# A change to a kernel

A Trainium2 kernel in raw Bass. Each change is traced through the code before it is run; then its result is given, and at the end why.

## The inputs

From the reference program:

~~~python
kernel_name = 'mk_decoder_postln_d2_seqx_r8_93bd35'
~~~

The reference program's inputs, by name, type and shape:

~~~text
x: float32 [32, 100, 256]
ctx_2048: float32 [32, 1444, 256]
mask_BxS2_bk0: bool [32, 1444]
L0_attn_ln_g: float32 [256]
L0_attn_ln_b: float32 [256]
L0_attn_Wq: float32 [256, 256]
L0_attn_bq: float32 [256]
L0_attn_Wk: float32 [256, 256]
L0_attn_bk: float32 [256]
L0_attn_Wv: float32 [256, 256]
L0_attn_bv: float32 [256]
L0_attn_Wo: float32 [256, 256]
L0_attn_bo: float32 [256]
L0_ffn_Wg: float32 [8, 256, 256]
L0_ffn_Wu: float32 [8, 256, 256]
L0_ffn_Wd: float32 [8, 256, 256]
L0_ffn_Wr: float32 [256, 8]
L0_ffn_temperature: float32 [1]
L1_attn_wq: float32 [256, 256]
L1_attn_bq: float32 [256]
L1_attn_wk: float32 [256, 256]
L1_attn_bk: float32 [256]
L1_attn_wv: float32 [256, 256]
L1_attn_bv: float32 [256]
L1_attn_wp: float32 [256, 256]
L1_attn_bp: float32 [256]
L1_ffn_w_gate: int8 [256, 1024]
L1_ffn_w_up: int8 [256, 1024]
L1_ffn_w_down: int8 [1024, 256]
L1_ffn_s_gate: float32 [1024]
L1_ffn_s_up: float32 [1024]
L1_ffn_s_down: float32 [256]
~~~

## The kernel

This version passes the check below. Parts that the changes do not touch are left out, as marked.

~~~python
import concourse.bass as bass
from concourse import mybir
from contextlib import ExitStack
F32 = mybir.dt.float32
BF16 = mybir.dt.bfloat16
U8 = mybir.dt.uint8
I8 = mybir.dt.int8
ALU = mybir.AluOpType
ACT = mybir.ActivationFunctionType
AX = mybir.AxisListType
BATCH, SEQ, DIM, HEADS = 32, 100, 256, 16
HD = DIM // HEADS
KD = DIM // 128
HPB = 128 // HD
CTX = 1444
# ... lines 16 to 19 left out
BANK = 512
# ... lines 21 to 25 left out
    def sbuf(self, name, shape, dt=F32):
        return self.stack.enter_context(self.nc.sbuf_tensor(f"{self.prefix}_{name}", shape, dt))
    def psum(self, name, shape, dt=F32):
        return self.stack.enter_context(self.nc.psum_tensor(f"{self.prefix}_{name}", shape, dt))
    def sem(self, name):
        sem = self.nc.alloc_semaphore(f"{self.prefix}_{name}")
        self.sems.append(sem)
        return sem
# ... lines 34 to 37 left out
def after(engine, sem, count):
    if not isinstance(count, int) or count > 0:
        engine.wait_ge(sem, count)
class Chain:
    def __init__(self, engine, sem):
        self.engine, self.sem, self.origin, self.n = engine, sem, 0, 0
# ... lines 44 to 49 left out
def self_attention_pass(nc, prefix, x_tokens, x_dram, ident, minus_half, wq, bq, wk, bk, wv, bv, wo, bo, ln_g, ln_b):
    pre_norm = ln_g is not None
    with ExitStack() as stack:
        mem = Memory(nc, stack, prefix)
# ... lines 54 to 85 left out
        score_ps = mem.psum("score_ps", [128, 4, BANK])
# ... lines 87 to 102 left out
        attended, mixed_ready = mem.sem("attended"), mem.sem("mixed_ready")
        mixed_turned, mixed_t_ready = mem.sem("mixed_turned"), mem.sem("mixed_t_ready")
        projected, x_bias_ready = mem.sem("projected"), mem.sem("x_bias_ready")
        summed_done, var_ready, rstd_ready, x_new = (mem.sem("summed_done"), mem.sem("var_ready"),
                                                     mem.sem("rstd_ready"), mem.sem("x_new"))
# ... lines 108 to 111 left out
        with nc.Block() as block:
# ... lines 113 to 130 left out
            def _(pool):
# ... lines 132 to 151 left out
                def residual_bias(i):
                    after(pool, summed_done, i)
# ... lines 154 to 159 left out
                def values(i):
                    pool.wait_ge(v_copied, i + 1)
                    after(pool, attended, i)
# ... lines 163 to 165 left out
                def step(i, back=True, ahead=True):
                    if back:
                        residual_bias(i - 2)
                    if ahead:
                        norm_power(i + 1)
                    if back:
                        final_power(i - 2)
                    values(i)
                norm_power(0)
                step(0, back=False)
                step(1, back=False)
                with pool.Fori(2, BATCH - 1) as i:
# ... lines 178 to 183 left out
            def _(act):
# ... lines 185 to 196 left out
                def turned_copy(i, t):
                    act.wait_ge(turned, TURNS * i + t + 1)
                    if t == 0:
                        after(act, attended, i)
# ... lines 201 to 207 left out
                def step(i):
                    queries(i)
                    values_copy(i)
                    turned_copy(i - 1, 0)
                    turned_copy(i - 1, 1)
                    exponentials(i)
# ... lines 214 to 217 left out
                with act.Fori(2, BATCH) as i:
# ... lines 219 to 222 left out
            def _(pe):
# ... lines 224 to 231 left out
                def project(i):
                    pe.wait_ge(xt_ready, i + 1)
                    after(pe, turned_copied, TURNS * (i - 1) if not isinstance(i, int) or i >= 1 else 0)
# ... lines 235 to 246 left out
                def scores(i):
# ... lines 248 to 250 left out
                    for b in range(4):
                        k, half = b // 2, b % 2
                        nc.tensor.matmul(score_ps[0:SEQ, b, 0:4 * SEQ], q_t[:, k, :],
                                         k_heads[:, k, 4 * half:4 * half + 4, :], start=True, stop=False)
                        last = nc.tensor.matmul(score_ps[0:SEQ, b, 0:4 * SEQ], ident_bf[0:SEQ, 0:SEQ], causal[:, :],
                                                start=False, stop=True)
                    last.then_inc(scores_done, 1)
                def turn_probs(i, t):
                    if t == 0:
                        pe.wait_ge(probs_ready, i + 1)
                        pe.wait_ge(v_copied, BATCH if isinstance(i, int) and i == BATCH - 1 else i + 2)
                    else:
                        pe.wait_ge(turned_copied, TURNS * i + t)
                    for h in range(HT):
                        last = nc.tensor.transpose(turn_ps[0:SEQ, h // 4, (h % 4) * SEQ:(h % 4 + 1) * SEQ],
                                                   probs[:, HT * t + h, :], ident[0:SEQ, 0:SEQ])
                    last.then_inc(turned, 1)
                def attend(i):
                    pe.wait_ge(turned_copied, TURNS * (i + 1))
                    pe.wait_ge(v_ready, i + 1)
                    after(pe, summed_done, i)
                    for h in range(HEADS):
                        last = nc.tensor.matmul(out_ps[0:SEQ, (HD + 1) * h:(HD + 1) * (h + 1)], probs_t[:, h, :],
                                                v_ones[:, h, :], start=True, stop=True)
                    last.then_inc(attended, 1)
# ... lines 276 to 287 left out
                def step(i, back=True, ahead=True):
                    project(i)
                    if back:
                        turn_mixed(i - 2)
                    scores(i)
                    if back:
                        project_out(i - 2)
                    turn_probs(i - 1, 0)
                    if ahead:
                        turn_x(i + 1)
                    turn_probs(i - 1, 1)
                    attend(i - 1)
# ... lines 300 to 303 left out
                step(1, back=False)
                with pe.Fori(2, BATCH - 1) as i:
# ... lines 306 to 309 left out
                turn_probs(BATCH - 1, 0)
                turn_probs(BATCH - 1, 1)
                attend(BATCH - 1)
# ... lines 313 to 315 left out
            def _(dve):
# ... lines 317 to 344 left out
                def keys(i):
# ... lines 346 to 355 left out
                def shift_scores(i):
                    dve.wait_ge(scores_done, i + 1)
                    view = score_ps[0:SEQ, :, 0:4 * SEQ].rearrange("q b (h k) -> q b h k", h=4)
# ... lines 359 to 364 left out
                def normalize(i):
                    dve.wait_ge(attended, i + 1)
# ... lines 367 to 377 left out
                def residual_norm(i):
                    dve.wait_ge(projected, i + 1)
                    dve.wait_ge(x_bias_ready, i + 1)
                    nc.vector.tensor_tensor(out=summed[:, :], in0=out_ps[0:SEQ, 0:DIM], in1=x_bias[:, :],
                                            op=ALU.add).then_inc(summed_done, 1)
                    dve.wait_ge(summed_done, i + 1)
                    nc.vector.bn_stats(stats[:, :], summed[:, :])
                    dve.drain()
                    chain(nc.vector.bn_aggr(mean_var[:, :], stats[:, :]))
                    nc.vector.tensor_scalar_add(var_eps[:, :], mean_var[:, 1:2], LN_EPS).then_inc(var_ready, 1)
                    dve.wait_ge(rstd_ready, i + 1)
                    nc.vector.tensor_scalar(x_tokens[:, i, :], summed[:, :], mean_var[:, 0:1], rstd[:, 0:1],
                                            ALU.subtract, ALU.mult).then_inc(x_new, 1)
                def links_before(i):
                    first = isinstance(i, int) and i == 1
                    return NORM_LINKS * (i + 1) + i + (i - 1) + (0 if first else i - 2)
                def step(i, back=True, ahead=True):
                    chain.begin(links_before(i))
                    keys(i)
                    if back:
                        mixed_copy(i - 2)
                    if ahead:
                        norm_before(i + 1)
                    shift_scores(i)
                    if back:
                        residual_norm(i - 2)
                    if ahead:
                        x_turned(i + 1)
                    normalize(i - 1)
                    assert chain.n == 2 + (1 if back else 0) + (NORM_LINKS if ahead else 0)
# ... lines 408 to 410 left out
                keys(0)
# ... lines 412 to 414 left out
                step(1, back=False)
                with dve.Fori(2, BATCH - 1) as i:
# ... lines 417 to 420 left out
                residual_norm(BATCH - 2)
                normalize(BATCH - 1)
                mixed_copy(BATCH - 1)
                residual_norm(BATCH - 1)
                dve.wait_ge(x_new, BATCH)
def load_pass(nc, prefix, x_tokens, source):
    with ExitStack() as stack:
        mem = Memory(nc, stack, prefix)
# ... lines 429 to 437 left out
        mem = Memory(nc, stack, prefix)
# ... lines 439 to 447 left out
        mem = Memory(nc, stack, "const")
# ... lines 449 to 458 left out
def experts_pass(nc, x_tokens, ident, minus_half, wg, wu, wd, wr, temperature):
# ... lines 460 to 466 left out
    with ExitStack() as stack:
        mem = Memory(nc, stack, "moe")
# ... lines 469 to 502 left out
        var_ready, rstd_ready, x_new = mem.sem("var_ready"), mem.sem("rstd_ready"), mem.sem("x_new")
        temp_ready, rows_ready = mem.sem("temp_ready"), mem.sem("rows_ready")
        WEIGHTS = 16 * 5
        with nc.Block() as block:
# ... lines 507 to 515 left out
            def _(pool):
# ... lines 517 to 521 left out
                with pool.Fori(0, GROUPS) as g:
# ... lines 523 to 527 left out
            def _(act):
# ... lines 529 to 538 left out
                def step(g):
                    act.wait_ge(logits_done, g + 1)
                    nc.scalar.activation(tanh_z[:, :, :],
                                         xt_ps[0:SEQ, 0, TOK:TOK + GROUP * EXPERTS].rearrange("s (r e) -> s r e", r=GROUP),
                                         ACT.Tanh, scale=half_inv_temp[:, 0:1]).then_inc(router_tanh, 1)
                    gate_tanh(g, 0)
                    act.wait_ge(distance_ready, g + 1)
                    nc.scalar.activation(narrow[:, :, :], dist[:, :, :], ACT.Exp, scale=-1.0 / 0.1)
                    nc.scalar.activation(wide[:, :, :], dist[:, :, :], ACT.Exp, scale=-1.0 / 0.3).then_inc(router_exp, 1)
                    for u in range(1, UNITS):
                        gate_tanh(g, u)
                step(0)
                with act.Fori(1, GROUPS) as g:
                    step(g)
            @block.tensor
            def _(pe):
# ... lines 555 to 600 left out
                with pe.Fori(1, GROUPS) as g:
                    step(g)
            @block.vector
            def _(dve):
# ... lines 605 to 676 left out
                def layer_norm(g):
# ... lines 678 to 689 left out
                    last.then_inc(x_new, 1)
                def step(g):
                    chain.begin(1 + g * LINKS)
                    gather_rows(g)
                    dve.wait_ge(xt_done, g + 1)
                    after(dve, gate_up_done, UNITS * g)
                    nc.vector.tensor_copy(x_t[:, :, :], xt_ps[:, :, 0:TOK]).then_inc(xt_ready, 1)
                    distances(g)
                    hidden(g, 0)
                    route(g)
                    hidden(g, 1)
                    for e in range(1, EXPERTS):
                        for f in range(FT):
                            hidden(g, FT * e + f)
                        add_expert(g, e - 1)
                    add_expert(g, EXPERTS - 1)
                    layer_norm(g)
                    assert chain.n == LINKS
                step(0)
                with dve.Fori(1, GROUPS) as g:
                    step(g)
                dve.wait_ge(x_new, GROUPS)
def quantized_ffn_pass(nc, x_tokens, ident, minus_half, w_gate, w_up, w_down, s_gate, s_up, s_down):
# ... lines 713 to 715 left out
    with ExitStack() as stack:
        mem = Memory(nc, stack, "qffn")
        packed = mem.sbuf("packed", [128, KD, INTER // 4], mybir.dt.int32)
        packed_up = mem.sbuf("packed_up", [128, KD, INTER // 4], mybir.dt.int32)
        packed_down = mem.sbuf("packed_down", [128, FT, DIM // 4], mybir.dt.int32)
# ... lines 721 to 747 left out
        var_ready, rstd_ready, x_new = mem.sem("var_ready"), mem.sem("rstd_ready"), mem.sem("x_new")
        WEIGHTS = 16 * 6
        with nc.Block() as block:
# ... lines 751 to 761 left out
            def _(pool):
                with pool.Fori(0, GROUPS) as g:
# ... lines 764 to 768 left out
            def _(act):
# ... lines 770 to 780 left out
                def step(g):
                    for u in range(FT):
                        gate_tanh(g, u)
                step(0)
                with act.Fori(1, GROUPS) as g:
                    step(g)
            @block.tensor
            def _(pe):
# ... lines 789 to 819 left out
                with pe.Fori(1, GROUPS) as g:
                    step(g)
            @block.vector
            def _(dve):
# ... lines 824 to 842 left out
                def step(g):
# ... lines 844 to 870 left out
                    last.then_inc(x_new, 1)
                    assert chain.n == LINKS
                step(0)
                with dve.Fori(1, GROUPS) as g:
                    step(g)
                dve.wait_ge(x_new, GROUPS)
TILES = 12
TILE = 120
LAST = CTX - (TILES - 1) * TILE
FOUR = 4
CHUNKS = TILES // FOUR
def tile_rows(t):
    return LAST if t == TILES - 1 else TILE
def chunk_columns(c):
    return c * FOUR * TILE, sum(tile_rows(t) for t in range(FOUR * c, FOUR * c + FOUR))
def load_context(engine, destination, ctx_row, arrived):
    body = (TILES - 1) * TILE
    engine.dma_start(destination[0:TILE, 0:TILES - 1, :],
                     ctx_row[0:body].rearrange("(p t) d -> p t d", t=TILES - 1)).then_inc(arrived, 16)
    engine.dma_start(destination[0:LAST, TILES - 1, :], ctx_row[body:CTX]).then_inc(arrived, 16)
# ... lines 891 to 905 stand in the diff
        part_max = mem.sbuf("part_max", [SEQ, 2])
        row_max = mem.sbuf("row_max", [SEQ, 1])
        neg_max = mem.sbuf("neg_max", [SEQ, 1])
        any_key = mem.sbuf("any_key", [SEQ, 1])
        part_sum = mem.sbuf("part_sum", [SEQ, 2])
        inv_sum = mem.sbuf("inv_sum", [SEQ, 1])
        factor = mem.sbuf("factor", [SEQ, 1])
        summed = mem.sbuf("summed", [SEQ, DIM])
        stats = mem.sbuf("stats", [SEQ, 6])
        mean_var = mem.sbuf("mean_var", [SEQ, 2])
        var_eps = mem.sbuf("var_eps", [SEQ, 1])
        rstd = mem.sbuf("rstd", [SEQ, 1])
        turn_ps = mem.psum("turn_ps", [128, 2, BANK])
# ... lines 919 to 926 stand in the diff
        copied_dve, copied_act = mem.sem("copied_dve"), mem.sem("copied_act")
        scores_done, max_ready, probs_ready = mem.sem("scores_done"), mem.sem("max_ready"), mem.sem("probs_ready")
        probs_turned, probs_copied, attended = mem.sem("probs_turned"), mem.sem("probs_copied"), mem.sem("attended")
        summed_done, var_ready, rstd_ready, x_new = (mem.sem("summed_done"), mem.sem("var_ready"),
                                                     mem.sem("rstd_ready"), mem.sem("x_new"))
        DVE_TURNS, ACT_TURNS = (TURNS + 1) // 2, TURNS // 2
        def turn_bank(p, u):
            return turn_ps[:, (TURNS * p + u) % 2, :]
        def previous_copied(engine, b, u):
            back = u - 2
            row = b if back >= 0 else b - 1
            back %= TURNS
            if back % 2 == 0:
# ... lines 940 to 976 stand in the diff
                    act.wait_ge(turned, TURNS * b + u + 1)
                    if u == 1:
# ... lines 979 to 985 stand in the diff
                    after(act, probs_turned, CHUNKS * b)
                    body = 2 * FOUR * TILE
                    nc.scalar.activation(probs[:, 0:body].rearrange("q (c k) -> q c k", c=2),
                                         score_ps[0:SEQ, 0:2, 0:FOUR * TILE], ACT.Exp, bias=neg_max[:, 0:1],
                                         scale=SCALE, accum_out=part_sum[:, 0:1])
                    nc.scalar.activation(probs[:, body:CTX], score_ps[0:SEQ, 2, 0:CTX - body], ACT.Exp,
                                         bias=neg_max[:, 0:1], scale=SCALE,
                                         accum_out=part_sum[:, 1:2]).then_inc(probs_ready, 1)
                def probs_copy(b, p, c):
                    act.wait_ge(probs_turned, CHUNKS * b + c + 1)
                    if c == 0:
                        after(act, attended, b)
                    bank = probs_ps[:, (CHUNKS * p + c) % 2, :]
                    full = FOUR if c < CHUNKS - 1 else FOUR - 1
                    last = nc.scalar.activation(probs_t[0:TILE, FOUR * c:FOUR * c + full, :],
                                                bank[0:TILE, 0:full * SEQ].rearrange("k (t q) -> k t q", t=full), ACT.Copy)
                    if full < FOUR:
                        last = nc.scalar.activation(probs_t[0:LAST, TILES - 1, :], bank[0:LAST, full * SEQ:FOUR * SEQ],
                                                    ACT.Copy)
                    last.then_inc(probs_copied, 1)
                def step(b, p):
# ... lines 1007 to 1023 stand in the diff
                def turn(b, p, j, u):
                    if u == 0:
                        pe.wait_ge(x_row_ready, b + 1)
                    if u == 1:
                        pe.wait_ge(keys_in[p], 32 * (j + 1))
                    previous_copied(pe, b, u)
                    bank = turn_bank(p, u)
                    if u == 0:
                        for k in range(KD):
                            last = nc.tensor.transpose(bank[:, k * SEQ:(k + 1) * SEQ],
                                                       x_row[p][:, k * 128:(k + 1) * 128], ident[0:SEQ, 0:SEQ])
                    else:
                        k, c = (u - 1) // CHUNKS, (u - 1) % CHUNKS
                        for n in range(FOUR):
                            t = FOUR * c + n
                            rows = tile_rows(t)
                            last = nc.tensor.transpose(bank[:, n * TILE:n * TILE + rows],
                                                       keys[p][0:rows, t, k * 128:(k + 1) * 128], ident[0:rows, 0:rows])
                    last.then_inc(turned, 1)
                def scores(b, p):
                    pe.wait_ge(mask_ready, b + 1)
                    pe.wait_ge(copied_dve, DVE_TURNS * (b + 1))
                    pe.wait_ge(copied_act, ACT_TURNS * (b + 1))
# ... lines 1047 to 1057 stand in the diff
                        pe.wait_ge(probs_ready, b + 1)
                    after(pe, probs_copied, CHUNKS * b + c - 1 if not isinstance(b, int) or CHUNKS * b + c >= 1 else 0)
                    bank = probs_ps[:, (CHUNKS * p + c) % 2, :]
                    for n in range(FOUR):
                        t = FOUR * c + n
                        rows = tile_rows(t)
                        last = nc.tensor.transpose(bank[0:rows, n * SEQ:(n + 1) * SEQ],
                                                   probs[:, t * TILE:t * TILE + rows], ident[0:SEQ, 0:SEQ])
                    last.then_inc(probs_turned, 1)
                def attend(b, p):
                    pe.wait_ge(probs_copied, CHUNKS * (b + 1))
                    after(pe, summed_done, b)
                    for t in range(TILES):
                        rows = tile_rows(t)
                        last = nc.tensor.matmul(out_ps[0:SEQ, 0:DIM], probs_t[0:rows, t, :], keys[p][0:rows, t, :],
                                                start=(t == 0), stop=(t == TILES - 1))
                    last.then_inc(attended, 1)
                def step(b, p, j):
# ... lines 1076 to 1094 stand in the diff
                FRONT_LINKS, BACK_LINKS = 2, 4
                def turn_copy(b, p, u):
                    dve.wait_ge(turned, TURNS * b + u + 1)
                    if u <= 2:
                        after(dve, scores_done, b)
                    bank = turn_bank(p, u)
                    if u == 0:
                        last = nc.vector.tensor_copy(x_t[:, :, :], bank[:, 0:KD * SEQ].rearrange("p (k s) -> p k s", k=KD))
# ... lines 1103 to 1109 stand in the diff
                    after(dve, scores_done, b - 1 if not isinstance(b, int) or b >= 1 else 0)
# ... lines 1111 to 1119 stand in the diff
                    after(dve, probs_ready, b)
                    nc.vector.tensor_reduce(part_max[:, 0:1], score_ps[0:SEQ, 0:2, 0:FOUR * TILE], AX.XY, ALU.max)
                    chain(nc.vector.tensor_reduce(part_max[:, 1:2], score_ps[0:SEQ, 2, 0:CTX - 2 * FOUR * TILE], AX.X, ALU.max))
                    chain(nc.vector.tensor_tensor(out=row_max[:, :], in0=part_max[:, 0:1], in1=part_max[:, 1:2], op=ALU.max))
                    nc.vector.tensor_scalar(neg_max[:, :], row_max[:, :], -SCALE, None, ALU.mult).then_inc(max_ready, 1)
                def sums(b):
                    dve.wait_ge(probs_ready, b + 1)
                    nc.vector.tensor_scalar(any_key[:, :], row_max[:, :], HIDDEN / 2, None, ALU.is_gt)
                    chain(nc.vector.tensor_tensor(out=inv_sum[:, :], in0=part_sum[:, 0:1], in1=part_sum[:, 1:2], op=ALU.add))
                    chain(nc.vector.reciprocal(inv_sum[:, :], inv_sum[:, :]))
# ... lines 1130 to 1135 stand in the diff
                    nc.vector.bn_stats(stats[:, :], summed[:, :])
# ... lines 1137 to 1167 stand in the diff
    PARTS_K = (0, 1, 2, 0, 1, 0)
    STACK = len(PARTS_Q) * HD
    ROWS = STACK + 3
    SCALE = float(HD) ** -0.5
    HIDDEN_SCORE = -10000.0
    REACH = CTX - SEQ - (TILES - 1) * TILE
    FOUR_Q = FOUR * SEQ
    VALUE = HD + 1
    KEY_UNITS = KD * CHUNKS
    HH = HEADS // 2
    MAX_CHUNK = 482
    HIDES_AT = (TILES - 1) * TILE - (CHUNKS - 1) * MAX_CHUNK
    NEG_ROW = STACK
    FULL = 128
    KEY_COLUMNS = (TILES - 1) * TILE + FULL
# ... lines 1183 to 1188 left out
    def unit_plan(b):
        kept = UNITS
        if isinstance(b, int) and b < 2:
            kept = [x for x in kept if x[0] != "out" and (b > 0 or x != ("neg", 3, 1))]
        if isinstance(b, int) and b == LAST_ROW:
            kept = [x for x in kept if x[0] in ("out", "hidden", "neg") or x == ("query", 4, 1)]
        return [(kind, s, n, at) for at, (kind, s, n) in enumerate(kept)]
    def units_of(b):
        return len(unit_plan(b))
    parts_dram = nc.dram_tensor("key_parts", (2, KD, 3, 128, CTX), BF16, kind="Internal").ap()
    with ExitStack() as stack:
        mem = Memory(nc, stack, "cross")
        keys = [mem.sbuf(f"keys{p}", [LAST, TILES, DIM]) for p in range(2)]
        values = [mem.sbuf(f"values{p}", [LAST, TILES, VALUE_COLUMNS]) for p in range(2)]
        parts = mem.sbuf("parts", [128, 3, KD, CTX], BF16)
        rest = mem.sbuf("rest", [128, 2, FOUR * TILE + LAST - TILE])
# ... lines 1205 to 1217 left out
        probs = mem.sbuf("probs", [LAST, 2, CHUNKS, FOUR_Q])
# ... lines 1219 to 1229 left out
        hides = mem.sbuf("hides", [LAST, SEQ])
        hides_bf = mem.sbuf("hides_bf", [LAST, SEQ], BF16)
# ... lines 1232 to 1239 left out
        keys_in = [mem.sem(f"keys_in{p}") for p in range(2)]
# ... lines 1241 to 1258 left out
        def number(x):
            return isinstance(x, int)
        def rows_before(n, back):
            return max(n - back, 0) if number(n) else n - back
# ... lines 1263 to 1272 left out
        with nc.Block() as block:
            @block.sync
            def _(sp):
                def load_keys(n, p):
# ... lines 1277 to 1279 left out
                    load_context(sp, keys[p], ctx[n], keys_in[p])
# ... lines 1281 to 1289 left out
                def stack_keys(n, p, j, k):
# ... lines 1291 to 1296 left out
                    for block_row, part in enumerate(PARTS_K):
                        sp.dma_start(key_op[p][HD * block_row:HD * (block_row + 1), HH * k:HH * (k + 1), 0:CTX],
# ... lines 1299 to 1302 left out
                def step(b, p, j):
                    prepare = not number(b) or b < LAST_ROW
                    if not number(b) or b >= 2:
                        store(b - 2)
                    if not number(b) or b >= 1:
                        load_residual(b - 1)
                    if prepare:
                        load_queries(b + 1)
                    if not number(b) or b + 2 <= LAST_ROW:
                        load_keys(b + 2, p)
                    if prepare:
                        write_parts(b + 1, 1 - p, 0)
                        write_parts(b + 1, 1 - p, 1)
                        stack_keys(b + 1, 1 - p, j + p, 0)
                    if prepare:
                        stack_keys(b + 1, 1 - p, j + p, 1)
# ... lines 1319 to 1326 left out
                with sp.Fori(1, BATCH // 2 - 1) as j:
# ... lines 1328 to 1336 left out
            def _(pool):
# ... lines 1338 to 1350 left out
                for p in range(2):
                    chain(nc.gpsimd.memset(values[p][:, :, :], 1.0))
                    chain(nc.gpsimd.memset(key_op[p][STACK:ROWS, :, 0:CTX], 1.0))
                    chain(nc.gpsimd.memset(key_op[p][:, :, CTX:KEY_COLUMNS], 1.0))
# ... lines 1355 to 1362 left out
                def copy_values(b, p, j):
                    pool.wait_ge(keys_in[p], 32 * (j + 1))
                    after(pool, applied, HEADS * rows_before(b, 1))
                    plain(head_values(p)[0:TILE, 0:TILES - 1, :, 0:HD],
                          keys[p][0:TILE, 0:TILES - 1, :].rearrange("k t (h e) -> k t h e", h=HEADS))
                    plain(head_values(p)[:, TILES - 1, :, 0:HD],
                          keys[p][:, TILES - 1, :].rearrange("k (h e) -> k h e", h=HEADS)).then_inc(values_ready, 1)
                def low_parts(n, u, before):
                    k, c = u // CHUNKS, u % CHUNKS
                    at, width = chunk_columns(c)
                    pool.wait_ge(turn_free, before + 1)
                    chain(plain(parts[:, 1, k, at:at + width], rest[:, u % 2, 0:width]))
                    nc.gpsimd.tensor_tensor(out=parts[:, 2, k, at:at + width], in0=rest[:, u % 2, 0:width],
                                            in1=parts[:, 1, k, at:at + width], op=ALU.subtract).then_inc(low_ready, 1)
# ... lines 1377 to 1392 left out
                def step(b, p, j):
                    copy_values(b, p, j)
                    if not number(b) or b >= 2:
                        power(b - 2)
                    for kind, s, n, at in unit_plan(b):
                        if kind == "key":
                            low_parts(b + 1, n, first_unit(b) + at)
                        if kind == "key" and n == 1:
                            split_queries(b + 1)
# ... lines 1402 to 1413 left out
                with pool.Fori(1, BATCH // 2 - 1) as j:
# ... lines 1415 to 1421 left out
            def _(act):
                act.wait_ge(consts_ready, CONSTS)
                def hi_part(n, p, j, u):
                    k, c = u // CHUNKS, u % CHUNKS
                    at, width = chunk_columns(c)
# ... lines 1427 to 1429 left out
                    nc.scalar.activation(parts[:, 0, k, at:at + width], turn_ps[:, 0:width], ACT.Copy).then_inc(hi_ready, 1)
# ... lines 1431 to 1437 left out
                def neg_copy(r, p, half):
                    act.wait_ge(neg_turned, 2 * r + half + 1)
                    at = slice(HH * half, HH * (half + 1))
                    nc.scalar.activation(query_op[p][NEG_ROW:ROWS, at, :],
# ... lines 1442 to 1453 left out
                def exponentials(r, h):
# ... lines 1455 to 1459 left out
                    nc.scalar.activation(probs[:, h % 2, :, :], prob_ps[0:LAST, :, 0:FOUR_Q], ACT.Exp,
# ... lines 1461 to 1465 left out
                def step(b, p, j):
                    plan = {s: (kind, n) for kind, s, n, _ in unit_plan(b)}
                    if not number(b) or b >= 2:
                        copy_out(b - 2)
                    for s in range(HEADS):
                        if not number(b) or b >= 1:
                            exponentials(b - 1, s)
                        kind, n = plan.get(s, (None, 0))
                        if kind == "key":
                            hi_part(b + 1, 1 - p, j + p, n)
                        if kind == "hidden":
                            hidden_values(b, p)
                        if kind == "query":
                            query_copy(b if n == 1 else b + 1, p if n == 1 else 1 - p, n)
                        if kind == "neg":
                            neg_copy(b - n, 1 - p if n == 1 else p, n)
                        if s == 4 and (not number(b) or b >= 1):
                            hidden_probability(b - 1, 1 - p)
# ... lines 1484 to 1488 left out
                with act.Fori(1, BATCH // 2 - 1) as j:
# ... lines 1490 to 1501 left out
            def _(pe):
                pe.wait_ge(consts_ready, CONSTS)
                def turn_keys(n, p, j, u, before):
                    k, c = u // CHUNKS, u % CHUNKS
                    if u == 0:
                        pe.wait_ge(keys_in[p], 32 * (j + 1))
                    after(pe, turn_free, before)
                    for i in range(FOUR):
                        t = FOUR * c + i
                        rows = tile_rows(t)
                        last = nc.tensor.transpose(turn_ps[:, i * TILE:i * TILE + rows],
                                                   keys[p][0:rows, t, k * 128:(k + 1) * 128], ident[0:rows, 0:rows])
                    last.then_inc(key_turned, 1)
                def turn_queries(n, half, before):
                    pe.wait_ge(q_parts_ready, n + 1)
                    pe.wait_ge(turn_free, before)
                    bank = turn_ps[:, :].bitcast(BF16)
                    for i in range(HH):
                        last = nc.tensor.transpose(bank[0:STACK, i * SEQ:(i + 1) * SEQ],
# ... lines 1521 to 1523 left out
                def sum_hidden(b, p, before):
                    pe.wait_ge(values_ready, b + 1)
                    pe.wait_ge(turn_free, before)
                    nc.tensor.matmul(turn_ps[0:SEQ, 0:HEADS * VALUE], hides[:, :],
                                     values[p][:, TILES - 1, 0:HEADS * VALUE],
                                     start=True, stop=True).then_inc(hidden_turned, 1)
                def turn_neg(r, half, before):
                    pe.wait_ge(neg_parts_ready, 2 * r + half + 1)
                    pe.wait_ge(turn_free, before)
                    bank = turn_ps[:, :].bitcast(BF16)
                    for i in range(HH):
                        last = nc.tensor.transpose(bank[NEG_ROW:ROWS, i * SEQ:(i + 1) * SEQ],
                                                   neg_parts[:, HH * half + i, :], ident_bf[0:SEQ, 0:SEQ])
                    last.then_inc(neg_turned, 1)
                def head_scores(p, h):
                    for t in range(TILES):
                        target = prob_ps[0:FULL, t // FOUR, (t % FOUR) * SEQ:(t % FOUR + 1) * SEQ]
                        if t == TILES - 1:
                            nc.tensor.matmul(target, ident_bf[0:LAST, 0:FULL], hides_bf[:, :], start=True, stop=False)
                        last = nc.tensor.matmul(target, key_op[p][:, h, t * TILE:t * TILE + FULL],
                                                query_op[p][:, h, :], start=(t < TILES - 1), stop=True)
# ... lines 1545 to 1576 left out
                def apply(r, p, h):
# ... lines 1578 to 1581 left out
                    for t in range(TILES):
                        rows = tile_rows(t)
                        last = nc.tensor.matmul(out_ps[OUT_ROWS * i:OUT_ROWS * (i + 1), SEQ * g:SEQ * (g + 1)],
                                                values[p][0:rows, t, VALUE * h:VALUE * h + OUT_ROWS],
                                                probs[0:rows, h % 2, t // FOUR, (t % FOUR) * SEQ:(t % FOUR + 1) * SEQ],
                                                start=(t == 0), stop=(t == TILES - 1))
                    last.then_inc(applied, 1)
                def step(b, p, j):
                    plan = {s: (kind, n, at) for kind, s, n, at in unit_plan(b)}
                    going = not number(b) or b >= 1
                    for s in range(HEADS):
# ... lines 1593 to 1595 left out
                        kind, n, at = plan.get(s, (None, 0, 0))
                        before = first_unit(b) + at
# ... lines 1598 to 1616 left out
                with pe.Fori(1, BATCH // 2 - 1) as j:
# ... lines 1618 to 1633 left out
            def _(dve):
                chain = Chain(dve, dve_chain_sem)
                dve.wait_ge(consts_ready, CONSTS)
                def key_rest(n, u, before):
                    width = chunk_columns(u % CHUNKS)[1]
# ... lines 1639 to 1644 left out
                    at = chunk_columns(c)[0]
                    nc.vector.tensor_tensor(out=rest[:, u % 2, 0:width], in0=turn_ps[:, 0:width],
                                            in1=parts[:, 0, k, at:at + width], op=ALU.subtract).then_inc(turn_free, 1)
# ... lines 1648 to 1654 left out
                def negate(r, half):
# ... lines 1656 to 1658 left out
                    at = slice(HH * half, HH * (half + 1))
                    chain(nc.vector.tensor_tensor(out=row_max[:, at], in0=part_max[:, at, 0], in1=part_max[:, at, 1],
                                                  op=ALU.max))
                    chain(nc.vector.tensor_scalar(neg_max[:, at], row_max[:, at], floor[:, 0:1], -1.0, ALU.max, ALU.mult))
                    chain(nc.vector.tensor_copy(neg_parts[:, at, 0], neg_max[:, at]))
                    chain(nc.vector.tensor_tensor(out=neg_rest[:, at], in0=neg_max[:, at], in1=neg_parts[:, at, 0],
                                                  op=ALU.subtract))
                    chain(nc.vector.tensor_copy(neg_parts[:, at, 1], neg_rest[:, at]))
                    nc.vector.tensor_tensor(out=neg_parts[:, at, 2], in0=neg_rest[:, at], in1=neg_parts[:, at, 1],
# ... lines 1668 to 1692 left out
                def scale_rows(r):
                    dve.wait_ge(rstd_ready, r + 1)
                    after(dve, x_out, 16 * r)
                    nc.vector.tensor_scalar(result[:, :], attn[:, :], mean_var[:, 0:1], rstd[:, 0:1],
                                            ALU.subtract, ALU.mult).then_inc(finished, 1)
# ... lines 1698 to 1701 left out
                def step(b, p, j):
                    chain.begin(links_before(b))
                    plan = {s: (kind, n, at) for kind, s, n, at in unit_plan(b)}
                    for s in range(HEADS):
                        head_max(b, s)
                        if s == 2 and (not number(b) or b >= 1):
                            negate(b - 1, 1)
                            hidden_power(b - 1)
                        if s == 3 and (not number(b) or b >= 2):
                            scale_rows(b - 2)
                        if s == 11:
                            negate(b, 0)
                        kind, n, at = plan.get(s, (None, 0, 0))
                        if kind == "key":
                            key_rest(b + 1, n, first_unit(b) + at)
                        if kind == "out":
                            finish(b - 2, p, first_unit(b) + at)
# ... lines 1719 to 1722 left out
                with dve.Fori(1, BATCH // 2 - 1) as j:
# ... lines 1724 to 1732 left out
                scale_rows(LAST_ROW - 1)
                finish(LAST_ROW, 1, units + 2)
                scale_rows(LAST_ROW)
# ... lines 1736 to 1739 left out
        mem = Memory(nc, outer, "shared")
# ... lines 1741 to 1762 left out
def kernel(**inputs):
# ... lines 1764 to 1768 left out
    for name,a in inputs.items():
        a=np.ascontiguousarray(a)
        if a.dtype.itemsize==1: a=a.view(np.int32)
# ... lines 1772 to 1777 left out
~~~

## The check

Each version is built for the chip and then run in the instruction-level simulator with its race detector on. The run must end, and the outputs must be finite and agree with the reference within bounds. A version can fail by a data race, a semaphore race, a deadlock, NaN or inf, wrong values, a read of memory that it has not written, or a refusal by the build. The simulator fills memory that was never written with NaN and refuses most reads of bytes that still belong to an earlier tile.

## Change 1, to the kernel above

~~~diff
--- before.py
+++ after.py
@@ -891,15 +891,16 @@
 def memory_attention_pass(nc, x_tokens, ctx, mask_words, ident, minus_half):
     SCALE = float(DIM) ** -0.5
     HIDDEN = NEG / SCALE
+    AHEAD = 4
     TURNS = 1 + KD * CHUNKS
     with ExitStack() as stack:
         mem = Memory(nc, stack, "memory")
-        keys = [mem.sbuf(f"keys{p}", [LAST, TILES, DIM]) for p in range(2)]
+        keys = [mem.sbuf(f"keys{p}", [LAST, TILES, DIM]) for p in range(AHEAD)]
         keys_t = [mem.sbuf(f"keys_t{p}", [128, KD, CTX]) for p in range(2)]
-        mask_row = [mem.sbuf(f"mask_row{p}", [1, CTX // 4], mybir.dt.int32) for p in range(2)]
+        mask_row = [mem.sbuf(f"mask_row{p}", [1, CTX // 4], mybir.dt.int32) for p in range(AHEAD)]
         mask_bias = [mem.sbuf(f"mask_bias{p}", [1, CTX], BF16) for p in range(2)]
         ones_row = mem.sbuf("ones_row", [1, SEQ], BF16)
-        x_row = [mem.sbuf(f"x_row{p}", [SEQ, DIM]) for p in range(2)]
+        x_row = [mem.sbuf(f"x_row{p}", [SEQ, DIM]) for p in range(AHEAD)]
         x_t = mem.sbuf("x_t", [128, KD, SEQ])
         probs = mem.sbuf("probs", [SEQ, CTX])
         probs_t = mem.sbuf("probs_t", [LAST, TILES, SEQ])
@@ -919,8 +920,8 @@
         score_ps = mem.psum("score_ps", [128, CHUNKS, BANK])
         probs_ps = mem.psum("probs_ps", [128, 2, BANK])
         out_ps = mem.psum("out_ps", [128, BANK])
-        keys_in = [mem.sem(f"keys_in{p}") for p in range(2)]
-        mask_in = [mem.sem(f"mask_in{p}") for p in range(2)]
+        keys_in = [mem.sem(f"keys_in{p}") for p in range(AHEAD)]
+        mask_in = [mem.sem(f"mask_in{p}") for p in range(AHEAD)]
         ones_ready, dve_chain_sem, pool_chain_sem = mem.sem("ones_ready"), mem.sem("dve_order"), mem.sem("pool_order")
         x_row_ready, mask_ready = mem.sem("x_row_ready"), mem.sem("mask_ready")
         turned = mem.sem("turned")
@@ -940,37 +941,40 @@
                 after(engine, copied_dve, DVE_TURNS * row + back // 2 + 1 if not isinstance(row, int) or row >= 0 else 0)
             else:
                 after(engine, copied_act, ACT_TURNS * row + back // 2 + 1 if not isinstance(row, int) or row >= 0 else 0)
+        def reused(b):
+            return b - AHEAD + 1 if not isinstance(b, int) or b >= AHEAD else 0
         with nc.Block() as block:
             @block.sync
             def _(sp):
                 def load(b, p):
-                    after(sp, attended, b - 1 if not isinstance(b, int) or b >= 1 else 0)
+                    after(sp, attended, reused(b))
                     load_context(sp, keys[p], ctx[b], keys_in[p])
-                    after(sp, mask_ready, b - 1 if not isinstance(b, int) or b >= 1 else 0)
+                    after(sp, mask_ready, reused(b))
                     sp.dma_start(mask_row[p][:, :], mask_words[bass.ds(b, 1), :]).then_inc(mask_in[p], 16)
-                load(0, 0)
-                load(1, 1)
-                with sp.Fori(1, BATCH // 2) as j:
-                    load(2 * j, 0)
-                    load(2 * j + 1, 1)
+                for p in range(AHEAD):
+                    load(p, p)
+                with sp.Fori(1, BATCH // AHEAD) as j:
+                    for p in range(AHEAD):
+                        load(AHEAD * j + p, p)
             @block.gpsimd
             def _(pool):
                 nc.gpsimd.memset(ones_row[:, :], 1.0).then_inc(ones_ready, 1)
                 def front(b, p):
-                    after(pool, summed_done, b - 1 if not isinstance(b, int) or b >= 1 else 0)
+                    after(pool, summed_done, reused(b))
                     nc.gpsimd.tensor_copy(x_row[p][:, :], x_tokens[:, b, :]).then_inc(x_row_ready, 1)
                 def back(b):
                     pool.wait_ge(var_ready, b + 1)
                     nc.gpsimd.tensor_tensor(out=rstd[:, :], in0=var_eps[:, :], in1=minus_half[0:SEQ, :],
                                             op=ALU.pow).then_inc(rstd_ready, 1)
-                front(0, 0)
-                front(1, 1)
+                for p in range(AHEAD):
+                    front(p, p)
                 back(0)
-                with pool.Fori(1, BATCH // 2) as j:
-                    for p in range(2):
-                        front(2 * j + p, p)
-                        back(2 * j + p - 1)
-                back(BATCH - 1)
+                with pool.Fori(1, BATCH // AHEAD) as j:
+                    for p in range(AHEAD):
+                        front(AHEAD * j + p, p)
+                        back(AHEAD * (j - 1) + p + 1)
+                for b in range(BATCH - AHEAD + 1, BATCH):
+                    back(b)
             @block.scalar
             def _(act):
                 def key_copy(b, p, u):
@@ -979,7 +983,7 @@
                         after(act, scores_done, b - 1 if not isinstance(b, int) or b >= 1 else 0)
                     k, c = (u - 1) // CHUNKS, (u - 1) % CHUNKS
                     at, width = chunk_columns(c)
-                    nc.scalar.activation(keys_t[p][:, k, at:at + width], turn_bank(p, u)[:, 0:width],
+                    nc.scalar.activation(keys_t[p % 2][:, k, at:at + width], turn_bank(p, u)[:, 0:width],
                                          ACT.Copy).then_inc(copied_act, 1)
                 def exponentials(b):
                     act.wait_ge(max_ready, b + 1)
@@ -1007,17 +1011,18 @@
                     for u in range(1, TURNS, 2):
                         key_copy(b, p, u)
                     for c in range(CHUNKS):
-                        probs_copy(b - 1, 1 - p, c)
+                        probs_copy(b - 1, (p - 1) % AHEAD, c)
                     exponentials(b)
                 for u in range(1, TURNS, 2):
                     key_copy(0, 0, u)
                 exponentials(0)
-                step(1, 1)
-                with act.Fori(1, BATCH // 2) as j:
-                    for p in range(2):
-                        step(2 * j + p, p)
+                for p in range(1, AHEAD):
+                    step(p, p)
+                with act.Fori(1, BATCH // AHEAD) as j:
+                    for p in range(AHEAD):
+                        step(AHEAD * j + p, p)
                 for c in range(CHUNKS):
-                    probs_copy(BATCH - 1, 1, c)
+                    probs_copy(BATCH - 1, AHEAD - 1, c)
             @block.tensor
             def _(pe):
                 pe.wait_ge(ones_ready, 1)
@@ -1047,11 +1052,11 @@
                     after(pe, probs_ready, b)
                     for c in range(CHUNKS):
                         at, width = chunk_columns(c)
-                        nc.tensor.matmul(score_ps[0:SEQ, c, 0:width], ones_row[:, :], mask_bias[p][:, at:at + width],
+                        nc.tensor.matmul(score_ps[0:SEQ, c, 0:width], ones_row[:, :], mask_bias[p % 2][:, at:at + width],
                                          start=True, stop=False)
                         for k in range(KD):
                             last = nc.tensor.matmul(score_ps[0:SEQ, c, 0:width], x_t[:, k, :],
-                                                    keys_t[p][:, k, at:at + width], start=False, stop=(k == KD - 1))
+                                                    keys_t[p % 2][:, k, at:at + width], start=False, stop=(k == KD - 1))
                     last.then_inc(scores_done, 1)
                 def turn_probs(b, p, c):
                     if c == 0:
@@ -1076,19 +1081,20 @@
                     for u in range(TURNS):
                         turn(b, p, j, u)
                     for c in range(CHUNKS):
-                        turn_probs(b - 1, 1 - p, c)
+                        turn_probs(b - 1, (p - 1) % AHEAD, c)
                     scores(b, p)
-                    attend(b - 1, 1 - p)
+                    attend(b - 1, (p - 1) % AHEAD)
                 for u in range(TURNS):
                     turn(0, 0, 0, u)
                 scores(0, 0)
-                step(1, 1, 0)
-                with pe.Fori(1, BATCH // 2) as j:
-                    for p in range(2):
-                        step(2 * j + p, p, j)
+                for p in range(1, AHEAD):
+                    step(p, p, 0)
+                with pe.Fori(1, BATCH // AHEAD) as j:
+                    for p in range(AHEAD):
+                        step(AHEAD * j + p, p, j)
                 for c in range(CHUNKS):
-                    turn_probs(BATCH - 1, 1, c)
-                attend(BATCH - 1, 1)
+                    turn_probs(BATCH - 1, AHEAD - 1, c)
+                attend(BATCH - 1, AHEAD - 1)
             @block.vector
             def _(dve):
                 chain = Chain(dve, dve_chain_sem)
@@ -1103,7 +1109,7 @@
                     else:
                         k, c = (u - 1) // CHUNKS, (u - 1) % CHUNKS
                         at, width = chunk_columns(c)
-                        last = nc.vector.tensor_copy(keys_t[p][:, k, at:at + width], bank[:, 0:width])
+                        last = nc.vector.tensor_copy(keys_t[p % 2][:, k, at:at + width], bank[:, 0:width])
                     last.then_inc(copied_dve, 1)
                 def hide(b, p, j):
                     dve.wait_ge(mask_in[p], 16 * (j + 1))
@@ -1111,9 +1117,9 @@
                     flags = mask_row[p][:, :].bitcast(U8)
                     body = (TILES - 1) * TILE
                     nc.vector.tensor_scalar(
-                        mask_bias[p][:, 0:body].rearrange("o (t p) -> o p t", p=TILE),
+                        mask_bias[p % 2][:, 0:body].rearrange("o (t p) -> o p t", p=TILE),
                         flags[:, 0:body].rearrange("o (p t) -> o p t", p=TILE), -HIDDEN, HIDDEN, ALU.mult, ALU.add)
-                    nc.vector.tensor_scalar(mask_bias[p][:, body:CTX], flags[:, body:CTX], -HIDDEN, HIDDEN,
+                    nc.vector.tensor_scalar(mask_bias[p % 2][:, body:CTX], flags[:, body:CTX], -HIDDEN, HIDDEN,
                                             ALU.mult, ALU.add).then_inc(mask_ready, 1)
                 def maximum(b):
                     dve.wait_ge(scores_done, b + 1)
@@ -1130,6 +1136,7 @@
                     chain(nc.vector.tensor_tensor(out=factor[:, :], in0=inv_sum[:, :], in1=any_key[:, :], op=ALU.mult))
                 def residual_norm(b, p):
                     dve.wait_ge(attended, b + 1)
+                    after(dve, x_new, b)
                     nc.vector.scalar_tensor_tensor(out=summed[:, :], in0=out_ps[0:SEQ, 0:DIM], scalar=factor[:, 0:1],
                                                    in1=x_row[p][:, :], op0=ALU.mult, op1=ALU.add).then_inc(summed_done, 1)
                     dve.wait_ge(summed_done, b + 1)
@@ -1137,31 +1144,37 @@
                     dve.drain()
                     chain(nc.vector.bn_aggr(mean_var[:, :], stats[:, :]))
                     nc.vector.tensor_scalar_add(var_eps[:, :], mean_var[:, 1:2], LN_EPS).then_inc(var_ready, 1)
+                def scale_rows(b):
                     dve.wait_ge(rstd_ready, b + 1)
                     nc.vector.tensor_scalar(x_tokens[:, b, :], summed[:, :], mean_var[:, 0:1], rstd[:, 0:1],
                                             ALU.subtract, ALU.mult).then_inc(x_new, 1)
                 def step(b, p, j):
                     chain.begin(FRONT_LINKS + (b - 1) * (FRONT_LINKS + BACK_LINKS))
                     turn_copy(b, p, 0)
+                    if not isinstance(b, int) or b >= 2:
+                        scale_rows(b - 2)
                     sums(b - 1)
                     for u in range(2, TURNS, 2):
                         turn_copy(b, p, u)
                     hide(b, p, j)
                     maximum(b)
-                    residual_norm(b - 1, 1 - p)
+                    residual_norm(b - 1, (p - 1) % AHEAD)
                     assert chain.n == FRONT_LINKS + BACK_LINKS
                 chain.begin(0)
                 for u in range(0, TURNS, 2):
                     turn_copy(0, 0, u)
                 hide(0, 0, 0)
                 maximum(0)
-                step(1, 1, 0)
-                with dve.Fori(1, BATCH // 2) as j:
-                    for p in range(2):
-                        step(2 * j + p, p, j)
+                for p in range(1, AHEAD):
+                    step(p, p, 0)
+                with dve.Fori(1, BATCH // AHEAD) as j:
+                    for p in range(AHEAD):
+                        step(AHEAD * j + p, p, j)
                 chain.begin(FRONT_LINKS + (BATCH - 1) * (FRONT_LINKS + BACK_LINKS))
                 sums(BATCH - 1)
-                residual_norm(BATCH - 1, 1)
+                scale_rows(BATCH - 2)
+                residual_norm(BATCH - 1, AHEAD - 1)
+                scale_rows(BATCH - 1)
                 dve.wait_ge(x_new, BATCH)
 def cross_attention_pass(nc, x_in_dram, ctx, x_out_dram, ident):
     PARTS_Q = (0, 0, 0, 1, 1, 2)
~~~

### Trace

1. Hunks in order.
- Constants and buffers: `AHEAD = 4`; `keys`, `mask_row`, `x_row` go from two slots to four, while `keys_t` and `mask_bias` stay at two.
- Semaphores: `keys_in` and `mask_in` become four each.
- `reused(b)`, SP `load` and its loop: waits on `attended` and `mask_ready` move to the new distance.
- Pool `front`/`back`: wait on `summed_done`, loop by fours, longer tail.
- ACT: `keys_t[p % 2]`, previous slot `(p - 1) % AHEAD`, loop by fours.
- PE: `mask_bias[p % 2]`, `keys_t[p % 2]`, previous slot, loop.
- DVE: the same indices; `residual_norm` gains `after(dve, x_new, b)`; its tail becomes `scale_rows`, run one step later.

2. Does the SBUF space still fit? Per partition: `keys` 4 × 12288 = 49152 bytes, `keys_t` 2 × 11552 = 23104, `mask_row` 4 × 1444 = 5776, `mask_bias` 2 × 2888 = 5776, `x_row` 4 × 1024 = 4096, `probs` 5776, `probs_t` 4800, and a few KiB of small tiles. That is about 100 KiB. `x_tokens`, if it holds 32 rows of 256 fp32, adds 32 KiB. The Trainium skill gives about 208 KiB usable, so there is a wide margin, though other shared constants are not all printed. PSUM is not altered.

3. Can a load overwrite a slot still in use? `load(4, 0)` waits `attended >= reused(4) = 1`, so attend(0) has finished. On PE, `turn(0, ...)` reads `keys[0]` before attend(0), and the Trainium skill says matmuls start and complete in program order. Load(18, 2) waits 15, which is attend(14); load(31, 3) waits 28, which is attend(27). Each matches the former occupant b-4. Mask: load(4) waits `mask_ready >= 1`, given by the last instruction of hide(0). Hide's two `tensor_scalar` reads precede that increment on DVE, whose queue is strict FIFO. Closed.

4. Are the DMA semaphore counts right? `keys_in[p]` gets 32 per load, and PE waits `32 * (j + 1)`. Rows 1 to 3 use `step(p, p, 0)`, so 32; row 18 has j=4, p=2: the fifth load of that slot, 160; row 31 has j=7: 256, eight loads. `mask_in[p]` likewise reaches 128. Could a later load fill an earlier count? Load b+4 is issued only after attended b+1, which follows PE's wait for row b; the mask DMA follows `mask_ready` b+1, after DVE's wait. One load per slot is in flight, and one slot has one semaphore, so no count is mixed.

5. Does `x_row` have its writer in time and its readers done? `front(4, 0)` waits `summed_done >= 1`, so residual_norm(0) has read slot 0. PE's transpose of `x_row[0]` for row 0 precedes scores(0), hence attended 1, hence summed 1. PE waits `x_row_ready >= b + 1`; fronts run in row order. `front(b)` reads `x_tokens[:, b, :]` before `scale_rows(b)` writes that row, because the path to `rstd_ready` runs through the copied row.

6. Do indices computed from p still agree with row parity? TURNS = 1 + 2·3 = 7, so `(7p + u) % 2` depends on p's parity; `(3p + c) % 2` likewise. With rows 4j + p, parity of p equals parity of b. The previous slot for p=0 is 3, parity 1, as row b-1 requires. `keys_t[p % 2]` is still guarded two rows back: ACT waits `scores_done` b-1, which is scores(b-2); DVE waits `scores_done >= b` at `u <= 2`. `mask_bias[p % 2]` is guarded by `scores_done` b-1. `attend` and `residual_norm` take `keys` and `x_row` at `(p - 1) % AHEAD`, the slot of row b-1: row 4 takes slot 3, loaded with row 3. All consistent.

7. Does Pool cover every row of `back`, and can it block? Fronts 0–3, back(0); j=1: front(4), back(1), front(5), back(2), front(6), back(3), front(7), back(4); j=7 ends front(31), back(28); the tail is range(29, 32). Every row 0 to 31 appears once and in order. DVE step 2 needs `rstd_ready >= 1`, supplied by back(0) after four unblocked fronts. In general scale_rows(b-2) needs back(b-2), behind front(b+1), which needs `summed_done >= b - 2`, from residual_norm(b-3), run in step b-2. Front(b) is behind back(b-4), which needs `var_ready` b-3 from step b-3. No cycle appears.

8. Does deferring the scaling expose `summed`, `mean_var`, `var_eps` or `rstd`? Step b runs `scale_rows(b - 2)`, then `residual_norm(b - 1)`, which waits `x_new >= b - 1`. `scale_rows(b - 2)` makes exactly b-1 increments, so the reads of `summed`, `mean_var` and `rstd` are complete before `summed` is overwritten. The Trainium skill warns that the DRAIN after every DVE op does not make a same-engine read-after-write safe; for this write after a read, the semaphore wait supplies the order. `var_eps` was read by back(b-2), whose `rstd_ready` `scale_rows` waited on. Pool's next write of `rstd`, back(b-1), waits `var_ready >= b`, raised after that `x_new` wait. `mean_var` was completed by the chained `bn_aggr`.

9. First and last trips of DVE: step(1) skips scaling, and `after(dve, x_new, 0)` emits nothing. Step(2) scales row 0 and needs `x_new >= 1`. Step(31) scales row 29 and normalizes row 30. The tail runs sums(31), scale_rows(30), residual_norm(31) with `x_new >= 31`, scale_rows(31), then waits 32. All 32 rows are written. Chain links: maximum gives 2, sums 3, `bn_aggr` 1, total 6 = FRONT_LINKS + BACK_LINKS; `scale_rows` adds none, so the assert and `chain.begin` hold.

10. Are the waits removed from the end of `residual_norm` needed by others? `factor` and `stats` are covered: sums(b-1) writes `factor` after an earlier `summed_done` wait; `stats` is covered by the chained `bn_aggr`. `out_ps` reuse is still guarded by `after(pe, summed_done, b)`. New register expressions such as `AHEAD * (j - 1) + p + 1` are sums and products by constants, like `(b - 1) * (FRONT_LINKS + BACK_LINKS)`. Four more semaphores are allocated; the total cannot be formed from the printed lines.

11. Weighing: no fault followed from the counts. The riskiest new access is the overwrite of `summed` and `mean_var` while a deferred `scale_rows` may read them, closed by `after(dve, x_new, b)`. The next is the reuse of `keys[p]`, closed by `reused(b)` on `attended`. The forecast is a pass, with the unprinted semaphore total as the residue.

Verdict before the run: it passes the check (chance of passing: 92 in 100).

### Result

The version passed the check.

## Why change 1 passed

A near version failed with a data race:

~~~text
RaceCondition: Single-core race (core 0)
WRITE(memory_summed) without proper synchronization with prior op READ(memory_summed) which is DVE instruction #1179, but this WRITE is only synchronized with DVE instructions through #1178.
[cut]
~~~

From that version to this one:

~~~diff
--- before.py
+++ after.py
@@ -1137,4 +1137,5 @@
                 def residual_norm(b, p):
                     dve.wait_ge(attended, b + 1)
+                    after(dve, x_new, b)
                     nc.vector.scalar_tensor_tensor(out=summed[:, :], in0=out_ps[0:SEQ, 0:DIM], scalar=factor[:, 0:1],
                                                    in1=x_row[p][:, :], op0=ALU.mult, op1=ALU.add).then_inc(summed_done, 1)
~~~

The risk lies in moving the scaling out of `residual_norm`. `scale_rows(b)` still reads `summed` and `mean_var`, and the next row's `scalar_tensor_tensor` overwrites `summed`. The line that orders them is `after(dve, x_new, b)`: before row b is written, rows 0 to b-1 have raised `x_new` b times.

The near version differs only by lacking this line. Its message says that a WRITE of `memory_summed` is not ordered with READ DVE instruction #1179, being synchronized only through #1178. It does not name the call. The tail fits best: `sums(BATCH - 1)` ends in a chained multiply, `scale_rows(BATCH - 2)` comes next, and then `residual_norm(BATCH - 1, AHEAD - 1)`. The chain wait covers the multiply, likely #1178; the scaling, likely #1179, stands alone. The remaining wait, `attended`, says nothing about it.

Inside `step`, `sums(b - 1)` follows `scale_rows(b - 2)`, so its chain waits on later Vector instructions come between the read and the write. With the line, the tail waits for `x_new` 31, which row 30's scaling raises. The deciding rule comes from the message: a DVE write to a tile that an earlier DVE instruction reads needs synchronization with that read, here a wait. The Trainium skill's Vector page warns likewise that the DRAIN does not make a same-engine read-after-write safe; this pair is a write after a read.

On a chip. No chip run of this version is shown, and a pass in the simulator leaves that open.

The trace in hindsight. The forecast was right. Step 8 decided it, by matching the read in `scale_rows` with the `x_new` wait, and step 9 recounted the tail: `x_new` 31 before row 31 is written. One phrase in step 8 is false: "`scale_rows(b - 2)` makes exactly b-1 increments". Each call makes one; the calls for rows 0 to b-2 make b-1 together, so the conclusion stands. Step 8 treated the danger as the same in every step and did not see that the tail is the place without chain waits in between. Step 2 left unprinted shared constants open, and step 10 the semaphore total; the successful build and run settle both.

To carry over. When the last reader of a single-buffered tile is deferred past other work on its engine, check the epilogue as well as the loop. The loop may order the next overwrite through waits on other instructions that the epilogue's order does not supply.
